# A change to a kernel

A Trainium2 kernel in raw Bass for eight cores. Each change is traced through the code before it is run; then its result is given, and at the end why.

## The inputs

From the reference program:

~~~python
kernel_name = 'mk_decoder_preln_d2_seqx_r4_1bd807'
~~~

The reference program's inputs, by name, type and shape, before any split over the cores:

~~~text
x: float32 [8, 256, 256]
ctx_1024: float32 [8, 77, 256]
mask_1x1xSxS2_fk1: float32 [1, 1, 256, 77]
L0_attn_w_qkv: float32 [768, 256]
L0_attn_b_qkv: float32 [768]
L0_attn_qn_w: float32 [16]
L0_attn_kn_w: float32 [16]
L0_attn_w_proj: float32 [256, 256]
L0_attn_b_proj: float32 [256]
L0_xattn_Wq: float32 [256, 256]
L0_xattn_Wk: float32 [256, 256]
L0_xattn_Wv: float32 [256, 256]
L0_xattn_gq: float32 [16]
L0_xattn_bq: float32 [16]
L0_xattn_gk: float32 [16]
L0_xattn_bk: float32 [16]
L0_xattn_Wo: float32 [256, 256]
L0_xattn_bo: float32 [256]
L0_ffn_centroids: float32 [16, 256]
L0_ffn_expert_biases: float32 [16]
L0_ffn_Wr: float32 [16, 256, 256]
L0_ffn_br: float32 [16, 256]
L0_ffn_Ws: float32 [2, 256, 256]
L0_ffn_bs: float32 [2, 256]
L1_attn_Wq: float32 [256, 256]
L1_attn_bq: float32 [256]
L1_attn_Wk: float32 [256, 256]
L1_attn_bk: float32 [256]
L1_attn_Wv: float32 [256, 256]
L1_attn_bv: float32 [256]
L1_attn_Wo: float32 [256, 256]
L1_attn_bo: float32 [256]
L1_attn_head_mask: float32 [16]
L1_xattn_wq_w: float32 [256, 256]
L1_xattn_wq_b: float32 [256]
L1_xattn_wk_w: float32 [256, 256]
L1_xattn_wk_b: float32 [256]
L1_xattn_wv_w: float32 [256, 256]
L1_xattn_wv_b: float32 [256]
L1_xattn_dense_w: float32 [256, 256]
L1_xattn_dense_b: float32 [256]
L1_ffn_sim_matrix: float32 [256, 8]
L1_ffn_gates: float32 [8]
L1_ffn_q_proj: float32 [8, 256, 128]
L1_ffn_k_proj: float32 [8, 256, 128]
L1_ffn_v_proj: float32 [8, 256, 128]
L1_ffn_o_proj: float32 [8, 128, 256]
~~~

## The kernel

This version passes the check below. Parts that the changes do not touch are left out, as marked.

~~~python
import numpy as np
from contextlib import ExitStack, contextmanager
import concourse.bass as bass
from concourse import mybir
# ... lines 5 to 11 stand in the diff
CORES = 8
S, C = 256, 256
SK = 77
H, DH = 16, 16
P = 128
T = S // P
CT = C // P
PARTS = 6
ROWS = PARTS * DH
HG = 4
G = H // HG
LN_EPS = 1e-5
RMS_EPS = 1e-6
SCALE = DH ** -0.5
N_ROUTED, N_ATTN = 16, 8
TILES_OF = (slice(0, 1), slice(1, 3))
# ... lines 28 to 34 stand in the diff
def wait_apart(engine):
    engine.nop(nofuse=True)
@contextmanager
def layer_block_of(nc, signals):
    with nc.Block() as block:
        yield block
    nc.clear_and_free_semaphores(signals)
    nc.all_engine_barrier()
def tile(t):
    return slice(t * P, (t + 1) * P)
def heads(g):
    return slice(g * HG, (g + 1) * HG)
Q_HIGH, K_HIGH = 0, 2
BOTH_HIGH = 2
BOTH_MIDDLE = 5
Q_MIDDLE, K_MIDDLE = 4, 1
Q_LOW, K_LOW = 3, 0
FIRST_MAXIMA, LEAD = 6, 8
def maxima_after(h):
    return range(max(FIRST_MAXIMA, h + LEAD - 1 if h else 0), min(h + LEAD, H))
def of_both(parts, t, q_block, k_block):
    v = parts[:, t, 0, :, q_block, :]
    return bass.AP(v.tensor, v.offset, [v.ap[0], (H * ROWS + (k_block - q_block) * DH, 2)] + list(v.ap[1:]))
def self_attention(nc, shared, name, wqkv, bqkv, wo, keys, gains=None, opening=None, wait_weights=None, wait_late=None, start_others=None):
    x = shared.x
    q_stack, k_stack = shared.q_stack, shared.k_stack
    with ExitStack() as ctx:
        def sb(n, shape, dt=fp32):
            return ctx.enter_context(nc.sbuf_tensor(f"{name}_{n}", shape, dt))
# ... lines 64 to 66 left out
        def signal(n):
            signals.append(nc.alloc_semaphore(f"{name}_{n}"))
            return signals[-1]
# ... lines 70 to 290 left out
        def _(act):
            def xn_transposed(t):
                act.wait_ge(xn_t_in_psum, t + 1)
                nc.scalar.activation(xn_t[:, :, tile(t)], xn_bank[t], ACT.Copy).then_inc(xn_t_done, 1)
# ... lines 295 to 303 left out
            def high(t):
                act.wait_ge(qk_ready, t + 1)
                for which, block in enumerate((Q_HIGH, K_HIGH)):
                    nc.scalar.activation(parts[:, t, which, :, block:block + 3, :],
                                         qk[:, t, which].rearrange("p (h d) -> p h d", d=DH).unsqueeze(2).broadcast_to([P, H, 3, DH]), ACT.Copy)\
                        .then_inc(high_done, 1)
            def middle_again(t):
                act.wait_ge(middle_done, t + 1)
                nc.scalar.activation(of_both(parts, t, Q_MIDDLE, K_MIDDLE), of_both(parts, t, BOTH_MIDDLE, BOTH_MIDDLE), ACT.Copy)\
                    .then_inc(middle_again_done, 1)
            def copy_k_stack(g):
                act.wait_ge(k_stack_in_psum, g + 1)
                nc.scalar.activation(k_stack[0:ROWS, heads(g), :], stack_view[0][0:ROWS], ACT.Copy).then_inc(k_stack_done, 1)
            def max_transposed(g):
                act.wait_ge(max_t_in_psum, g + 1)
                nc.scalar.activation(q_stack[ROWS:ROWS + 2 * HG, heads(g), :],
                                     max_t_view[g % 2].unsqueeze(1).broadcast_to([2 * HG, HG, S]), ACT.Copy).then_inc(max_t_done, 1)
# ... lines 321 to 358 left out
        def _(dve):
# ... lines 360 to 376 left out
            def split_rest(t):
# ... lines 378 to 380 left out
                nc.vector.tensor_tensor(rest_t, qk[:, t].rearrange(by_head, d=DH), of_both(parts, t, BOTH_HIGH, BOTH_HIGH), ALU.subtract)\
# ... lines 382 to 385 left out
                nc.vector.tensor_tensor(of_both(parts, t, Q_LOW, K_LOW), rest_t, of_both(parts, t, BOTH_MIDDLE, BOTH_MIDDLE), ALU.subtract)\
# ... lines 387 to 399 left out
            def max_parts(g):
# ... lines 401 to 403 left out
                nc.vector.tensor_tensor(neg_max_parts[:, :, g, 1], neg_max[:, :, heads(g)], neg_max_parts[:, :, g, 0], ALU.subtract)\
# ... lines 405 to 423 left out
            for t in range(T):
                nc.vector.tensor_scalar(xn[:, t], x[:, t, :], mean_var[:, t, 0:1], rstd[:, t:t + 1], ALU.subtract, ALU.mult)\
# ... lines 426 to 468 left out
class ContextKeys:
    def __init__(self, nc, shared, name, wkv, bkv=None, gain=None, offset=None, wq=None, wait=None):
        self.wait = wait
# ... lines 472 to 482 left out
    def copy(self, act, bank):
        act.wait_ge(self.in_psum, 1)
        self.nc.scalar.activation(self.shared.ctx_kv[0:SK, :], bank[0:SK, :], ACT.Copy).then_inc(self.copied, 1)
    def prepare(self, pool):
# ... lines 487 to 515 left out
        if self.wq is not None:
# ... lines 517 to 519 left out
            step(ops.tensor_tensor(wq, wq, shared.wq_sums[:, :].unsqueeze(2).broadcast_to([P, CT * H, DH]), ALU.subtract))
# ... lines 521 to 524 left out
        else:
# ... lines 526 to 528 left out
            step(ops.tensor_tensor(k, k, per_head(sums), ALU.subtract))
# ... lines 530 to 538 left out
            for part in range(C_ROWS):
                step(ops.tensor_copy(parts[:, :, ROWS + part], sums))
                if part + 1 < C_ROWS:
                    step(ops.tensor_tensor(sums, sums, parts[:, :, ROWS + part], ALU.subtract))
# ... lines 543 to 546 left out
        step(ops.tensor_tensor(k, k, block(BOTH_HIGH)[:, :, 0], ALU.subtract))
        for middle in (BOTH_MIDDLE, K_MIDDLE):
            step(ops.tensor_copy(block(middle)[:, :, 0], k))
        ops.tensor_tensor(block(K_LOW)[:, :, 0], k, block(BOTH_MIDDLE)[:, :, 0], ALU.subtract).then_inc(self.parts_done, 1)
# ... lines 551 to 560 left out
    def copy_stack(self, act, banks):
        for n in range(2):
            act.wait_ge(self.stack_in_psum, n + 1)
            self.nc.scalar.activation(self.shared.ctx_stack[0:self.rows, n * H // 2:(n + 1) * H // 2, :],
                                      self.stack_view(banks, n)[0:self.rows, :, 0:SK], ACT.Copy).then_inc(self.stack_done, 1)
def cross_attention(nc, shared, name, keys, wq, wo, bq=None, mask=None, at_end=None):
# ... lines 567 to 569 left out
    with ExitStack() as ctx:
        def sb(n, shape, dt=fp32):
            return ctx.enter_context(nc.sbuf_tensor(f"{name}_{n}", shape, dt))
# ... lines 573 to 575 left out
        def signal(n):
            signals.append(nc.alloc_semaphore(f"{name}_{n}"))
            return signals[-1]
# ... lines 579 to 776 left out
        def _(act):
            def xn_transposed(t):
                act.wait_ge(xn_t_in_psum, t + 1)
                nc.scalar.activation(xn_t[:, :, tile(t)], xn_bank[t], ACT.Copy).then_inc(xn_t_done, 1)
# ... lines 781 to 788 left out
            def high(t):
                act.wait_ge(q_done, t + 1)
                nc.scalar.activation(parts[:, t, :, Q_HIGH:Q_HIGH + 3, :], q[:, t].unsqueeze(2).broadcast_to([P, H, 3, DH]), ACT.Copy)\
                    .then_inc(high_done, 1)
            def copy_stack(g):
                act.wait_ge(stack_in_psum, g + 1)
                nc.scalar.activation(q_stack[0:ROWS, heads(g), :], stack_view[g % 2][0:ROWS], ACT.Copy).then_inc(even_stack_done, 1)
# ... lines 796 to 834 left out
        def _(dve):
# ... lines 836 to 845 left out
            def split_rest(t):
                dve.wait_ge(high_done, t + 1)
                nc.vector.tensor_tensor(rest[:, t], q[:, t], parts[:, t, :, Q_HIGH, :], ALU.subtract).then_inc(rest_done, 1)
# ... lines 849 to 852 left out
                nc.vector.tensor_tensor(parts[:, t, :, Q_LOW, :], rest[:, t], parts[:, t, :, Q_MIDDLE, :], ALU.subtract).then_inc(low_done, 1)
# ... lines 854 to 882 left out
            for t in range(T):
                nc.vector.tensor_scalar(xn[:, t], x[:, t, :], mean_var[:, t, 0:1], rstd[:, t:t + 1], ALU.subtract, ALU.mult)\
# ... lines 885 to 912 left out
                    copy_attn(g)
            for t in range(T):
                dve.wait_ge(out_in_psum, t + 1)
                nc.vector.tensor_tensor(x[:, t, :], out_bank[t], x[:, t, :], ALU.add).then_inc(x_done, 1)
            dve.wait_ge(x_done, T)
BANKS = 4
def shared_and_routed_experts(nc, shared, name, centroids, bias, wr, ws, wb):
    x = shared.x
    PAIRS = N_ROUTED // 2
    USES = PAIRS * T
    w_pair = [wr[:, :, 2 * n:2 * n + 2, :].rearrange("p a e c -> p a (e c)") for n in range(PAIRS)]
    with ExitStack() as ctx:
        def sb(n, shape, dt=fp32):
            return ctx.enter_context(nc.sbuf_tensor(f"{name}_{n}", shape, dt))
        def ps(n, shape, dt=fp32):
            return ctx.enter_context(nc.psum_tensor(f"{name}_{n}", shape, dt))
        signals = []
        def signal(n):
            signals.append(nc.alloc_semaphore(f"{name}_{n}"))
            return signals[-1]
        stats = sb("stats", [P, T, 6])
        mean_var = sb("mean_var", [P, T, 2])
        var_eps = sb("var_eps", [P, T])
# ... lines 936 to 945 stand in the diff
        neg_top = sb("neg_top", [P, T])
        exps = sb("exps", [P, T, N_ROUTED])
        total = sb("total", [P, T])
        recip = sb("recip", [P, T])
        softmax = sb("softmax", [P, T, N_ROUTED + 6])
        top = sb("top", [P, T, 8])
        best_two = sb("best_two", [P, T, 8])
        others = sb("others", [P, T, N_ROUTED + 6])
        gates = sb("gates", [P, T, 32])
        gates_t = sb("gates_t", [32, S])
        acc = un
        expert_bank = [ps(f"expert_bank{n}", [P, 2 * C]) for n in range(BANKS)]
        u_t_bank = [expert_bank[BANKS - T + t][:, 0:C].rearrange("p (c s) -> p c s", c=CT) for t in range(T)]
        logits_bank = ps("logits_bank", [P, T, N_ROUTED])
        gates_bank = ps("gates_bank", [32, S])
        shared_bank = ps("shared_bank", [P, T, C])
        constants_done = signal("constants_done")
        stats_done = signal("stats_done")
        moments_done = signal("moments_done")
        var_eps_done = signal("var_eps_done")
        rstd_done = signal("rstd_done")
# ... lines 967 to 976 stand in the diff
        logits_done = signal("logits_done")
        neg_top_done = signal("neg_top_done")
        exps_done = signal("exps_done")
        recip_done = signal("recip_done")
        softmax_done = signal("softmax_done")
        top_done = signal("top_done")
        best_two_done = signal("best_two_done")
        others_done = signal("others_done")
        gates_done = signal("gates_done")
        gates_t_in_psum = signal("gates_t_in_psum")
        gates_t_done = signal("gates_t_done")
        shared_in_psum = signal("shared_in_psum")
        expert_in_psum = signal("expert_in_psum")
        shared_added = signal("shared_added")
        first_added = signal("first_added")
        pair_added = signal("pair_added")
        block = ctx.enter_context(layer_block_of(nc, signals))
        @block.gpsimd
        def _(pool):
            constants = 0
            def constant(place, value):
                nonlocal constants
                constants += 1
                nc.gpsimd.memset(place, value).then_inc(constants_done, 1)
                pool.wait_ge(constants_done, constants)
            def low(pair):
                pool.wait_ge(w_high_done, pair + 1)
                nc.gpsimd.tensor_tensor(w_low[:, pair], w_pair[pair], w_high[:, pair].bitcast(fp32), ALU.subtract).then_inc(w_low_done, 1)
# ... lines 1005 to 1012 left out
            for pair in range(1, PAIRS):
                low(pair)
            pool.wait_ge(w_low_done, PAIRS)
        @block.tensor
        def _(pe):
            def transpose_u(t):
                pe.wait_ge(u_done, t + 1)
                for c in range(CT):
                    last = nc.tensor.transpose(u_t_bank[t][:, c, :], un[:, t, tile(c)], shared.ident[:, :])
                last.then_inc(u_t_in_psum, 1)
            def route():
                pe.wait_ge(u_t_done, T)
                for t in range(T):
                    for c in range(CT):
                        last = nc.tensor.matmul(logits_bank[:, t, :], u_t[:, c, tile(t)], centroids[:, c, :], start=(c == 0), stop=(c == CT - 1))
# ... lines 1028 to 1033 left out
            def shared_experts():
                for t in range(T):
                    for c in range(CT):
                        nc.tensor.matmul(shared_bank[:, t, :], u_t[:, c, tile(t)], ws[:, c, :], start=(t == 0 and c == 0), stop=False)
# ... lines 1038 to 1042 left out
            def experts(n):
                pair, t = n // T, n % T
                if n >= BANKS:
                    pe.wait_ge(pair_added, n - BANKS + 1)
                pe.wait_ge(u_high_done, t + 1)
                pe.wait_ge(w_high_done, pair + 1)
                products = ((u_high, w_high), (u_low, w_high), (u_high, w_low))
                for k, (u_part, w_part) in enumerate(products):
                    if k == 1:
                        pe.wait_ge(u_low_done, t + 1)
                    if k == 2:
                        pe.wait_ge(w_low_done, pair + 1)
                    for c in range(CT):
                        last = nc.tensor.matmul(expert_bank[n % BANKS][:, :], u_part[:, c, tile(t)], w_part[:, pair, c, :],
                                                start=(k == 0 and c == 0), stop=(k == len(products) - 1 and c == CT - 1))
                last.then_inc(expert_in_psum, 1)
            shared.keep_warm(expert_bank[0][:, 0:S], f"{name}_norm")
            for t in range(T):
                transpose_u(t)
            route()
            shared_experts()
            for n in range(USES):
                experts(n)
                if n == 1:
                    transpose_gates()
                if n == 2:
# ... lines 1069 to 1107 stand in the diff
                    .then_inc(logits_done, 1)
                dve.wait_ge(logits_done, 1)
                nc.vector.tensor_reduce(neg_top[:, :], logits[:, :, :], AX.X, ALU.max, negate=True).then_inc(neg_top_done, 1)
            def gate():
                dve.wait_ge(exps_done, T)
                nc.vector.reciprocal(recip[:, :], total[:, :]).then_inc(recip_done, 1)
                dve.wait_ge(recip_done, 1)
                dve.wait_ge(constants_done, 4)
                for t in range(T):
                    nc.vector.tensor_scalar(softmax[:, t, 0:N_ROUTED], exps[:, t, :], recip[:, t:t + 1], None, ALU.mult).then_inc(softmax_done, 1)
                for t in range(T):
                    dve.wait_ge(softmax_done, t + 1)
                    wait_apart(dve)
                    nc.vector.max(top[:, t, :], softmax[:, t, :]).then_inc(top_done, 1)
                dve.wait_ge(top_done, T)
                nc.vector.tensor_copy(best_two[:, :, 0:2], top[:, :, 0:2]).then_inc(best_two_done, 1)
                dve.wait_ge(best_two_done, 1)
                wait_apart(dve)
                for t in range(T):
                    nc.vector.match_replace(others[:, t, :], best_two[:, t, :], softmax[:, t, :], 0.0).then_inc(others_done, 1)
                dve.wait_ge(others_done, T)
                nc.vector.tensor_tensor(gates[:, :, 0:N_ROUTED], softmax[:, :, 0:N_ROUTED], others[:, :, 0:N_ROUTED], ALU.subtract)\
                    .then_inc(gates_done, 1)
            def add_u(t):
                nc.vector.tensor_tensor(acc[:, t, :], x[:, t, :], un[:, t, :], ALU.add).then_inc(shared_added, 1)
            def add_shared(t):
                dve.wait_ge(shared_in_psum, 1)
                dve.wait_ge(shared_added, t + 1)
                nc.vector.tensor_tensor(acc[:, t, :], shared_bank[:, t, :], acc[:, t, :], ALU.add).then_inc(shared_added, 1)
            def add_experts(n):
                e, t = 2 * (n // T), n % T
                dve.wait_ge(expert_in_psum, n + 1)
                for k in range(2):
                    if k == 1:
                        dve.wait_ge(first_added, n + 1)
                    elif n < T:
                        dve.wait_ge(shared_added, T + t + 1)
                    else:
                        dve.wait_ge(pair_added, n - T + 1)
                    dst = x[:, t, :] if n >= USES - T and k == 1 else acc[:, t, :]
                    nc.vector.scalar_tensor_tensor(dst, expert_bank[n % BANKS][:, k * C:(k + 1) * C], gates[:, t, e + k:e + k + 1],
                                                   acc[:, t, :], ALU.mult, ALU.add).then_inc((first_added, pair_added)[k], 1)
            for t in range(T):
                nc.vector.bn_stats(stats[:, t], x[:, t, :]).then_inc(stats_done, 1)
            for t in range(T):
                dve.wait_ge(stats_done, t + 1)
                wait_apart(dve)
# ... lines 1155 to 1168 stand in the diff
            dve.wait_ge(u_t_in_psum, T)
# ... lines 1170 to 1183 stand in the diff
def attention_of_experts(nc, shared, name, sim, gate, wqkv, wo, causal, store, wait_weights):
    x = shared.x
    with ExitStack() as ctx:
        def sb(n, shape, dt=fp32):
            return ctx.enter_context(nc.sbuf_tensor(f"{name}_{n}", shape, dt))
        def ps(n, shape, dt=fp32):
            return ctx.enter_context(nc.psum_tensor(f"{name}_{n}", shape, dt))
        signals = []
        def signal(n):
            signals.append(nc.alloc_semaphore(f"{name}_{n}"))
            return signals[-1]
        stats = sb("stats", [P, T, 6])
        mean_var = sb("mean_var", [P, T, 2])
        var_eps = sb("var_eps", [P, T])
        rstd = sb("rstd", [P, T])
        un = sb("un", [P, T, C])
        un_sq = sb("un_sq", [P, T, C])
        norm_sq = sb("norm_sq", [P, T])
# ... lines 1202 to 1211 stand in the diff
        sim_norm = sb("sim_norm", [P, N_ATTN])
        logits = sb("logits", [P, T, N_ATTN + 6])
        active = sb("active", [P, T, N_ATTN])
        n_active = sb("n_active", [P, T])
        inactive = sb("inactive", [P, T])
        top = sb("top", [P, T, 8])
        best_two = sb("best_two", [P, T, 8])
        others = sb("others", [P, T, N_ATTN + 6])
        fallback = sb("fallback", [P, T, N_ATTN])
        experts = sb("experts", [P, T, N_ATTN])
        gated = sb("gated", [P, T, N_ATTN])
        absent = sb("absent", [P, T, N_ATTN])
        gated_used = sb("gated_used", [P, T, N_ATTN])
        masked_logits = sb("masked_logits", [P, T, N_ATTN])
        neg_top = sb("neg_top", [P, T])
        route_exps = sb("route_exps", [P, T, N_ATTN])
        route_total = sb("route_total", [P, T])
        route_recip = sb("route_recip", [P, T])
        weights = sb("weights", [P, T, N_ATTN])
        out_weights = sb("out_weights", [P, T, N_ATTN])
        qkv = sb("qkv", [P, T, 3, P])
        qk_t = sb("qk_t", [P, 2, S])
        scores = sb("scores", [P, 3, P])
        neg_max = sb("neg_max", [P, T])
# ... lines 1236 to 1241 left out
        ring = [ps(f"ring{n}", [P, 4 * P]) for n in range(RING)]
        qk_t_bank = ps("qk_t_bank", [P, 2, S])
        route_bank = ps("route_bank", [P, 4, P])
        scores_bank = ps("scores_bank", [P, 4, P])
        attn_bank = ps("attn_bank", [P, 2, S])
        logits_bank = route_bank[:, 0, 0:T * N_ATTN].rearrange("p (t e) -> p t e", t=T)
        sim_bank = route_bank[:, 1, 0:N_ATTN]
        u_t_bank = [ring[RING - T + t][:, 0:C].rearrange("p (c s) -> p c s", c=CT) for t in range(T)]
        exps_t_bank = route_bank[:, 0:3, :]
        constants_done = signal("constants_done")
        sim_sq_done = signal("sim_sq_done")
        sim_sq_in_psum = signal("sim_sq_in_psum")
        sim_norm_sq_done = signal("sim_norm_sq_done")
        sim_norm_done = signal("sim_norm_done")
        sim_done = signal("sim_done")
        gate_done = signal("gate_done")
        stats_done = signal("stats_done")
        moments_done = signal("moments_done")
        var_eps_done = signal("var_eps_done")
        rstd_done = signal("rstd_done")
        u_done = signal("u_done")
        sq_done = signal("sq_done")
        norm_eps_done = signal("norm_eps_done")
# ... lines 1265 to 1274 stand in the diff
        logits_done = signal("logits_done")
        active_done = signal("active_done")
        n_active_done = signal("n_active_done")
        inactive_done = signal("inactive_done")
        top_done = signal("top_done")
        best_two_done = signal("best_two_done")
        others_done = signal("others_done")
        fallback_done = signal("fallback_done")
        experts_done = signal("experts_done")
        gated_done = signal("gated_done")
        absent_done = signal("absent_done")
        gated_used_done = signal("gated_used_done")
        masked_logits_done = signal("masked_logits_done")
        neg_top_done = signal("neg_top_done")
        route_exps_done = signal("route_exps_done")
        route_recip_done = signal("route_recip_done")
        weights_done = signal("weights_done")
        ring_filled = signal("ring_filled")
        ring_used = signal("ring_used")
        qk_t_in_psum = signal("qk_t_in_psum")
        qk_t_done = signal("qk_t_done")
        scores_in_psum = signal("scores_in_psum")
        scores_done = signal("scores_done")
# ... lines 1298 to 1306 left out
        PAIRS = N_ATTN // 2
        PROJECTED = T * N_ATTN
        def expert_of(t, i):
            return i if t == 0 else (PLAIN + i) % N_ATTN
        def whole(i):
            return wqkv[:, :, expert_of(1, i), :, :].rearrange("p a n d -> p a (n d)")
        block = ctx.enter_context(layer_block_of(nc, signals))
        @block.sync
        def _(sp):
            for t in range(T):
                sp.wait_ge(ring_used, PROJECTED + PAIRS * (t + 1))
                store(sp, t)
        @block.gpsimd
        def _(pool):
# ... lines 1321 to 1332 left out
            def low(i):
                pool.wait_ge(w_high_done, i + 1)
                nc.gpsimd.tensor_tensor(w_low[:, i], whole(i), w_high[:, i].bitcast(fp32), ALU.subtract).then_inc(w_low_done, 1)
# ... lines 1336 to 1348 left out
        @block.tensor
        def _(pe):
            def sim_norms():
                pe.wait_ge(sim_sq_done, 1)
                for c in range(CT):
                    last = nc.tensor.matmul(sim_bank, shared.ones[:, :], sim_sq[:, c, :], start=(c == 0), stop=(c == CT - 1))
                last.then_inc(sim_sq_in_psum, 1)
            def transpose_u(t):
                pe.wait_ge(u_done, t + 1)
                for c in range(CT):
                    last = nc.tensor.transpose(u_t_bank[t][:, c, :], un[:, t, tile(c)], shared.ident[:, :])
                last.then_inc(u_t_in_psum, 1)
            def route():
                pe.wait_ge(u_t_done, T)
                pe.wait_ge(sim_done, 1)
                for t in range(T):
                    for c in range(CT):
                        last = nc.tensor.matmul(logits_bank[:, t, :], u_t[:, c, tile(t)], sim[:, c, :], start=(c == 0), stop=(c == CT - 1))
                last.then_inc(logits_in_psum, 1)
            def project(t, i):
                use = t * N_ATTN + i
                bank = ring[use % RING][:, 0:3 * P]
                if use >= RING:
# ... lines 1372 to 1377 stand in the diff
                else:
                    split = i if t == 1 else i - PLAIN
                    pe.wait_ge(u_high_done, t + 1)
                    pe.wait_ge(w_high_done, split + 1)
                    products = ((u_high, w_high), (u_low, w_high), (u_high, w_low))
                    for k, (u_part, w_part) in enumerate(products):
                        if k == 1:
                            pe.wait_ge(u_low_done, t + 1)
                        if k == 2:
                            pe.wait_ge(w_low_done, split + 1)
                        for c in range(CT):
                            last = nc.tensor.matmul(bank, u_part[:, c, tile(t)], w_part[:, split, c, :],
                                                    start=(k == 0 and c == 0), stop=(k == len(products) - 1 and c == CT - 1))
                last.then_inc(ring_filled, 1)
            def transpose_qk(t):
                pe.wait_ge(ring_used, N_ATTN * (t + 1))
                if t == 1:
                    pe.wait_ge(qk_t_done, 1)
                for which in range(2):
                    last = nc.tensor.transpose(qk_t_bank[:, which, tile(t)], qkv[:, t, which, :], shared.ident[:, :])
                last.then_inc(qk_t_in_psum, 1)
            def attend(t):
                pe.wait_ge(qk_t_done, t + 1)
# ... lines 1401 to 1422 left out
            def output(t, pair):
                use = PROJECTED + t * PAIRS + pair
                pe.wait_ge(attn_done, t + 1)
                pe.wait_ge(ring_used, use - RING + 1)
                nc.tensor.matmul(ring[use % RING][:, :], attn_t[:, tile(t)], wo[:, 2 * pair:2 * pair + 2, :].rearrange("p a c -> p (a c)"),
# ... lines 1428 to 1456 left out
            for pair in range(PAIRS):
                output(1, pair)
        @block.scalar
        def _(act):
            def square(t):
                act.wait_ge(u_done, t + 1)
                nc.scalar.activation(un_sq[:, t, :], un[:, t, :], ACT.Square, accum_out=norm_sq[:, t:t + 1]).then_inc(sq_done, 1)
            def copy_u_t(t):
                act.wait_ge(u_t_in_psum, t + 1)
                nc.scalar.activation(u_t[:, :, tile(t)], u_t_bank[t], ACT.Copy).then_inc(u_t_done, 1)
            def exponentials_of_routes():
                act.wait_ge(neg_top_done, 1)
                for t in range(T):
                    nc.scalar.activation(route_exps[:, t, :], masked_logits[:, t, :], ACT.Exp, bias=neg_top[:, t:t + 1],
                                         accum_out=route_total[:, t:t + 1]).then_inc(route_exps_done, 1)
            def copy_qk_t(t):
                act.wait_ge(qk_t_in_psum, t + 1)
                nc.scalar.activation(qk_t[:, :, tile(t)], qk_t_bank[:, :, tile(t)], ACT.Copy).then_inc(qk_t_done, 1)
            def exponentials(t):
                act.wait_ge(max_done, t + 1)
                nc.scalar.activation(exps[:, TILES_OF[t], :], scores[:, TILES_OF[t], :], ACT.Exp, bias=neg_max[:, t:t + 1],
                                     accum_out=total[:, t:t + 1]).then_inc(exps_done, 1)
            def copy_exps_t(t):
                act.wait_ge(exps_t_in_psum, t + 1)
                nc.scalar.activation(exps_t[:, TILES_OF[t], :], exps_t_bank[:, TILES_OF[t], :], ACT.Copy).then_inc(exps_t_done, 1)
# ... lines 1482 to 1505 stand in the diff
                exponentials(t)
                copy_exps_t(t)
                copy_attn(t)
        @block.vector
        def _(dve):
            def gate_sigmoid():
                dve.wait_ge(gate_done, 1)
                nc.vector.tensor_scalar(gate[:, :], gate[:, :], 1.0, None, ALU.add).then_inc(gate_done, 1)
                dve.wait_ge(gate_done, 2)
                nc.vector.reciprocal(gate[:, :], gate[:, :]).then_inc(gate_done, 1)
                dve.wait_ge(gate_done, 3)
            def choose():
                dve.wait_ge(logits_in_psum, 1)
                dve.wait_ge(norm_done, 1)
                for t in range(T):
                    nc.vector.scalar_tensor_tensor(logits[:, t, 0:N_ATTN], logits_bank[:, t, :], norm_recip[:, t:t + 1],
                                                   gate[:, :], ALU.mult, ALU.subtract).then_inc(logits_done, 1)
                dve.wait_ge(logits_done, T)
                dve.wait_ge(constants_done, 2)
                real = logits[:, :, 0:N_ATTN]
                nc.vector.tensor_scalar(active[:, :, :], real, 0.0, None, ALU.is_gt).then_inc(active_done, 1)
                for t in range(T):
                    nc.vector.max(top[:, t, :], logits[:, t, :]).then_inc(top_done, 1)
# ... lines 1529 to 1536 left out
                for t in range(T):
                    nc.vector.match_replace(others[:, t, :], best_two[:, t, :], logits[:, t, :], 4.0).then_inc(others_done, 1)
                dve.wait_ge(others_done, T)
                nc.vector.tensor_tensor(fallback[:, :, :], others[:, :, 0:N_ATTN], real, ALU.not_equal).then_inc(fallback_done, 1)
                dve.wait_ge(fallback_done, 1)
                dve.wait_ge(inactive_done, 1)
                for t in range(T):
                    nc.vector.scalar_tensor_tensor(experts[:, t, :], fallback[:, t, :], inactive[:, t:t + 1], active[:, t, :],
                                                   ALU.mult, ALU.add).then_inc(experts_done, 1)
                dve.wait_ge(experts_done, T)
            def route_logits():
                nc.vector.tensor_scalar(gated[:, :, :], logits[:, :, 0:N_ATTN], 0.0, None, ALU.max).then_inc(gated_done, 1)
                nc.vector.tensor_scalar(absent[:, :, :], experts[:, :, :], 1.0, 1e9, ALU.subtract, ALU.mult).then_inc(absent_done, 1)
                dve.wait_ge(gated_done, 1)
                nc.vector.tensor_tensor(gated_used[:, :, :], gated[:, :, :], experts[:, :, :], ALU.mult).then_inc(gated_used_done, 1)
                dve.wait_ge(absent_done, 1)
                dve.wait_ge(gated_used_done, 1)
                nc.vector.tensor_tensor(masked_logits[:, :, :], absent[:, :, :], gated_used[:, :, :], ALU.add).then_inc(masked_logits_done, 1)
                dve.wait_ge(masked_logits_done, 1)
                nc.vector.tensor_reduce(neg_top[:, :], masked_logits[:, :, :], AX.X, ALU.max, negate=True).then_inc(neg_top_done, 1)
            def route_weights():
                dve.wait_ge(route_exps_done, T)
                nc.vector.reciprocal(route_recip[:, :], route_total[:, :]).then_inc(route_recip_done, 1)
                dve.wait_ge(route_recip_done, 1)
# ... lines 1561 to 1578 stand in the diff
                expert = experts[:, t, expert_of(t, i):expert_of(t, i) + 1]
                total_t = qkv[:, t].rearrange("p a d -> p (a d)")
                if i == 0:
                    nc.vector.tensor_scalar(total_t, ring[use % RING][:, 0:3 * P], expert, None, ALU.mult).then_inc(ring_used, 1)
                else:
                    dve.wait_ge(ring_used, use)
                    nc.vector.scalar_tensor_tensor(total_t, ring[use % RING][:, 0:3 * P], expert, total_t, ALU.mult, ALU.add)\
                        .then_inc(ring_used, 1)
            def maximum(t):
                tiles = TILES_OF[t]
                dve.wait_ge(scores_in_psum, t + 1)
                nc.vector.scalar_tensor_tensor(scores[:, tiles, :], scores_bank[:, tiles, :], P ** -0.5, causal[:, tiles, :], ALU.mult, ALU.add)\
                    .then_inc(scores_done, 1)
                dve.wait_ge(scores_done, t + 1)
                nc.vector.tensor_reduce(neg_max[:, t:t + 1], scores[:, tiles, :], AX.XY, ALU.max, negate=True).then_inc(max_done, 1)
            def weights_of_outputs(t):
                dve.wait_ge(exps_done, t + 1)
                nc.vector.reciprocal(recip[:, t:t + 1], total[:, t:t + 1]).then_inc(recip_done, 1)
                dve.wait_ge(recip_done, t + 1)
                dve.wait_ge(weights_done, T)
                nc.vector.tensor_scalar(out_weights[:, t, :], weights[:, t, :], recip[:, t:t + 1], None, ALU.mult).then_inc(out_weights_done, 1)
                dve.wait_ge(out_weights_done, t + 1)
            def add_output(t, pair):
                use = PROJECTED + t * PAIRS + pair
                bank = ring[use % RING][:, :].rearrange("p (a c) -> p a c", a=2)
                dve.wait_ge(ring_filled, use + 1)
                for k in range(2):
                    if k == 1:
                        dve.wait_ge(first_added, t * PAIRS + pair + 1)
                    elif pair >= 1:
                        dve.wait_ge(ring_used, use)
                    src = x[:, t, :] if pair == 0 and k == 0 else acc[:, t, :]
                    dst = x[:, t, :] if pair == PAIRS - 1 and k == 1 else acc[:, t, :]
                    nc.vector.scalar_tensor_tensor(dst, bank[:, k, :], out_weights[:, t, 2 * pair + k:2 * pair + k + 1], src, ALU.mult, ALU.add)\
                        .then_inc((first_added, ring_used)[k], 1)
            for t in range(T):
                nc.vector.bn_stats(stats[:, t], x[:, t, :]).then_inc(stats_done, 1)
            for t in range(T):
                dve.wait_ge(stats_done, t + 1)
                wait_apart(dve)
                nc.vector.bn_aggr(mean_var[:, t], stats[:, t]).then_inc(moments_done, 1)
            dve.wait_ge(moments_done, T)
            nc.vector.tensor_scalar(var_eps[:, :], mean_var[:, :, 1], LN_EPS, None, ALU.add).then_inc(var_eps_done, 1)
# ... lines 1622 to 1645 stand in the diff
            maximum(0)
            route_weights()
            for i in range(2, N_ATTN):
                add_projected(1, i)
            weights_of_outputs(0)
            add_output(0, 0)
            maximum(1)
            add_output(0, 1)
            add_output(0, 2)
            add_output(0, 3)
            weights_of_outputs(1)
            for pair in range(PAIRS):
                add_output(1, pair)
def decoder(nc, w, out):
    with ExitStack() as ctx:
        def sb(n, shape, dt=fp32):
            return ctx.enter_context(nc.sbuf_tensor(n, shape, dt))
        class Shared:
            pass
        shared = Shared()
        shared.x = sb("x_res", [P, T, C])
        shared.q_stack = sb("q_stack", [P, H, S], bf16)
        shared.k_stack = sb("k_stack", [P, H, S], bf16)
        shared.ident = sb("ident", [P, P])
# ... lines 1670 to 1765 left out
        class Opening:
# ... lines 1767 to 1794 left out
            def scalar(act):
# ... lines 1796 to 1798 left out
                nc.scalar.activation(rows, selection[ROWS:P, :].unsqueeze(1).unsqueeze(3).broadcast_to([P - ROWS, G, HG, S]), ACT.Copy)\
# ... lines 1800 to 1890 left out
~~~

## The check

Each version is built for the chip and then run in the instruction-level simulator with its race detector on. The run must end, and the outputs must be finite and agree with the reference within bounds. A version can fail by a data race, a semaphore race, a deadlock, NaN or inf, wrong values, a read of memory that it has not written, or a refusal by the build. The simulator fills memory that was never written with NaN and refuses most reads of bytes that still belong to an earlier tile.

## Change 1, to the kernel above

~~~diff
--- before.py
+++ after.py
@@ -5,7 +5,6 @@
 fp32 = mybir.dt.float32
 fp32r = mybir.dt.float32r
 bf16 = mybir.dt.bfloat16
-i32 = mybir.dt.int32
 ALU = mybir.AluOpType
 ACT = mybir.ActivationFunctionType
 AX = mybir.AxisListType
@@ -28,7 +27,6 @@
 NORM_EPS = 1e-12
 SK_PAD = 128
 LN_EXP_TABLES = "natural_log_exp_and_others"
-HIGH_BITS = -4096
 LEAST = float(np.finfo(np.float32).min)
 WARM = dict(a0_norm=20, a0_split=40, a0_head=2, x0_norm=14, x0_split=40, f0_norm=16,
             a1_norm=14, a1_split=10, a1_head=2, x1_norm=14, x1_split=19, x1_shift=9, x1_group=6, x1_end=6, f1_norm=20)
@@ -936,10 +934,8 @@
         rstd = sb("rstd", [P, T])
         un = sb("un", [P, T, C])
         u_t = sb("u_t", [P, CT, S])
-        u_bits = sb("u_bits", [P, CT, S])
         u_high = sb("u_high", [P, CT, S], fp32r)
         u_low = sb("u_low", [P, CT, S], fp32r)
-        w_bits = sb("w_bits", [P, 2, CT, 2 * C])
         w_high = sb("w_high", [P, PAIRS, CT, 2 * C], fp32r)
         w_low = sb("w_low", [P, PAIRS, CT, 2 * C], fp32r)
         logits = sb("logits", [P, T, N_ROUTED])
@@ -967,10 +963,8 @@
         u_done = signal("u_done")
         u_t_in_psum = signal("u_t_in_psum")
         u_t_done = signal("u_t_done")
-        u_bits_done = signal("u_bits_done")
         u_high_done = signal("u_high_done")
         u_low_done = signal("u_low_done")
-        w_bits_done = signal("w_bits_done")
         w_high_done = signal("w_high_done")
         w_low_done = signal("w_low_done")
         logits_in_psum = signal("logits_in_psum")
@@ -1069,39 +1063,30 @@
                     biases()
         @block.scalar
         def _(act):
-            def copy_w_high(pair):
-                act.wait_ge(w_bits_done, pair + 1)
-                nc.scalar.activation(w_high[:, pair], w_bits[:, pair % 2], ACT.Copy).then_inc(w_high_done, 1)
-            copy_w_high(0)
+            def round_w_high(pair):
+                nc.scalar.activation(w_high[:, pair], w_pair[pair], ACT.Copy).then_inc(w_high_done, 1)
+            round_w_high(0)
+            round_w_high(1)
             for t in range(T):
                 act.wait_ge(u_t_in_psum, t + 1)
                 nc.scalar.activation(u_t[:, :, tile(t)], u_t_bank[t], ACT.Copy).then_inc(u_t_done, 1)
             for t in range(T):
-                act.wait_ge(u_bits_done, t + 1)
-                nc.scalar.activation(u_high[:, :, tile(t)], u_bits[:, :, tile(t)], ACT.Copy).then_inc(u_high_done, 1)
-            copy_w_high(1)
+                nc.scalar.activation(u_high[:, :, tile(t)], u_t_bank[t], ACT.Copy).then_inc(u_high_done, 1)
+            round_w_high(2)
             act.wait_ge(neg_top_done, 1)
             for t in range(T):
                 nc.scalar.activation(exps[:, t, :], logits[:, t, :], ACT.Exp, bias=neg_top[:, t:t + 1], accum_out=total[:, t:t + 1])\
                     .then_inc(exps_done, 1)
             act.wait_ge(gates_t_in_psum, 1)
             nc.scalar.activation(gates_t[:, :], gates_bank[:, :], ACT.Copy).then_inc(gates_t_done, 1)
-            for pair in range(2, PAIRS):
-                copy_w_high(pair)
+            for pair in range(3, PAIRS):
+                round_w_high(pair)
         @block.vector
         def _(dve):
-            def take_w_high(pair):
-                if pair >= 2:
-                    dve.wait_ge(w_high_done, pair - 1)
-                nc.vector.tensor_scalar(w_bits[:, pair % 2].bitcast(i32), w_pair[pair].bitcast(i32), HIGH_BITS, None, ALU.bitwise_and)\
-                    .then_inc(w_bits_done, 1)
-            def split_u(t):
-                dve.wait_ge(u_t_done, t + 1)
-                nc.vector.tensor_scalar(u_bits[:, :, tile(t)].bitcast(i32), u_t[:, :, tile(t)].bitcast(i32), HIGH_BITS, None, ALU.bitwise_and)\
-                    .then_inc(u_bits_done, 1)
             def take_u_low(t):
-                dve.wait_ge(u_bits_done, t + 1)
-                nc.vector.tensor_tensor(u_low[:, :, tile(t)], u_t[:, :, tile(t)], u_bits[:, :, tile(t)], ALU.subtract).then_inc(u_low_done, 1)
+                dve.wait_ge(u_high_done, t + 1)
+                nc.vector.tensor_tensor(u_low[:, :, tile(t)], u_t[:, :, tile(t)], u_high[:, :, tile(t)].bitcast(fp32), ALU.subtract)\
+                    .then_inc(u_low_done, 1)
             def route():
                 dve.wait_ge(logits_in_psum, 1)
                 nc.vector.tensor_tensor(logits[:, :, :], logits_bank[:, :, :], bias[:, :].unsqueeze(1).broadcast_to([P, T, N_ROUTED]), ALU.add)\
@@ -1155,14 +1140,10 @@
                 nc.vector.bn_aggr(mean_var[:, t], stats[:, t]).then_inc(moments_done, 1)
             dve.wait_ge(moments_done, T)
             nc.vector.tensor_scalar(var_eps[:, :], mean_var[:, :, 1], LN_EPS, None, ALU.add).then_inc(var_eps_done, 1)
-            take_w_high(0)
             dve.wait_ge(rstd_done, 1)
             for t in range(T):
                 nc.vector.tensor_scalar(un[:, t], x[:, t, :], mean_var[:, t, 0:1], rstd[:, t:t + 1], ALU.subtract, ALU.mult)\
                     .then_inc(u_done, 1)
-            take_w_high(1)
-            for t in range(T):
-                split_u(t)
             for t in range(T):
                 take_u_low(t)
             route()
@@ -1170,14 +1151,10 @@
             for t in range(T):
                 add_u(t)
             gate()
-            take_w_high(2)
-            take_w_high(3)
             for t in range(T):
                 add_shared(t)
             for n in range(USES):
                 add_experts(n)
-                if n % T == T - 1 and 4 + n // T < PAIRS:
-                    take_w_high(4 + n // T)
             dve.wait_ge(pair_added, USES)
 RING = 4
 PLAIN = 4
@@ -1202,10 +1179,8 @@
         norm_sq_eps = sb("norm_sq_eps", [P, T])
         norm_recip = sb("norm_recip", [P, T])
         u_t = sb("u_t", [P, CT, S])
-        u_bits = sb("u_bits", [P, CT, S])
         u_high = sb("u_high", [P, CT, S], fp32r)
         u_low = sb("u_low", [P, CT, S], fp32r)
-        w_bits = sb("w_bits", [P, 2, CT, 3 * P])
         w_high = sb("w_high", [P, N_ATTN, CT, 3 * P], fp32r)
         w_low = sb("w_low", [P, N_ATTN, CT, 3 * P], fp32r)
         sim_sq = sb("sim_sq", [P, CT, N_ATTN])
@@ -1265,10 +1240,8 @@
         norm_done = signal("norm_done")
         u_t_in_psum = signal("u_t_in_psum")
         u_t_done = signal("u_t_done")
-        u_bits_done = signal("u_bits_done")
         u_high_done = signal("u_high_done")
         u_low_done = signal("u_low_done")
-        w_bits_done = signal("w_bits_done")
         w_high_done = signal("w_high_done")
         w_low_done = signal("w_low_done")
         logits_in_psum = signal("logits_in_psum")
@@ -1372,6 +1345,8 @@
                     pe.wait_ge(ring_used, use - RING + 1)
                 if t == 0 and i < PLAIN:
                     pe.wait_ge(u_t_done, t + 1)
+                    if use >= RING - T:
+                        pe.wait_ge(u_high_done, use - (RING - T) + 1)
                     for c in range(CT):
                         last = nc.tensor.matmul(bank, u_t[:, c, tile(t)], wqkv[:, c, expert_of(t, i), :, :].rearrange("p n d -> p (n d)"),
                                                 start=(c == 0), stop=(c == CT - 1))
@@ -1482,24 +1457,23 @@
             def copy_attn(t):
                 act.wait_ge(attn_in_psum, t + 1)
                 nc.scalar.activation(attn_t[:, tile(t)], attn_bank[:, 0, tile(t)], ACT.Copy).then_inc(attn_done, 1)
-            def copy_w_high(i):
-                act.wait_ge(w_bits_done, i + 1)
-                nc.scalar.activation(w_high[:, i], w_bits[:, i % 2], ACT.Copy).then_inc(w_high_done, 1)
-            def copy_u_high(t):
-                act.wait_ge(u_bits_done, t + 1)
-                nc.scalar.activation(u_high[:, :, tile(t)], u_bits[:, :, tile(t)], ACT.Copy).then_inc(u_high_done, 1)
+            def round_w_high(i):
+                nc.scalar.activation(w_high[:, i], whole(i), ACT.Copy).then_inc(w_high_done, 1)
+            def round_u_high(t):
+                nc.scalar.activation(u_high[:, :, tile(t)], u_t_bank[t], ACT.Copy).then_inc(u_high_done, 1)
             nc.scalar.activation(sim_sq[:, :, :], sim[:, :, :], ACT.Square).then_inc(sim_sq_done, 1)
             nc.scalar.activation(gate[:, :], gate[:, :], ACT.Exp, scale=-1.0).then_inc(gate_done, 1)
-            copy_w_high(0)
+            wait_weights(act)
+            round_w_high(0)
+            round_w_high(1)
             copy_u_t(0)
             copy_u_t(1)
+            for t in range(T):
+                round_u_high(t)
             square(0)
             square(1)
-            copy_w_high(1)
-            for t in range(T):
-                copy_u_high(t)
             for i in range(2, N_ATTN):
-                copy_w_high(i)
+                round_w_high(i)
             exponentials_of_routes()
             for t in range(T):
                 copy_qk_t(t)
@@ -1561,18 +1535,10 @@
                 for t in range(T):
                     nc.vector.scalar_tensor_tensor(weights[:, t, :], route_exps[:, t, :], route_recip[:, t:t + 1], experts[:, t, :],
                                                    ALU.mult, ALU.mult).then_inc(weights_done, 1)
-            def take_w_high(i):
-                if i >= 2:
-                    dve.wait_ge(w_high_done, i - 1)
-                nc.vector.tensor_scalar(w_bits[:, i % 2].bitcast(i32), whole(i).bitcast(i32), HIGH_BITS, None, ALU.bitwise_and)\
-                    .then_inc(w_bits_done, 1)
-            def take_u_high(t):
-                dve.wait_ge(u_t_done, t + 1)
-                nc.vector.tensor_scalar(u_bits[:, :, tile(t)].bitcast(i32), u_t[:, :, tile(t)].bitcast(i32), HIGH_BITS, None, ALU.bitwise_and)\
-                    .then_inc(u_bits_done, 1)
             def take_u_low(t):
-                dve.wait_ge(u_bits_done, t + 1)
-                nc.vector.tensor_tensor(u_low[:, :, tile(t)], u_t[:, :, tile(t)], u_bits[:, :, tile(t)], ALU.subtract).then_inc(u_low_done, 1)
+                dve.wait_ge(u_high_done, t + 1)
+                nc.vector.tensor_tensor(u_low[:, :, tile(t)], u_t[:, :, tile(t)], u_high[:, :, tile(t)].bitcast(fp32), ALU.subtract)\
+                    .then_inc(u_low_done, 1)
             def add_projected(t, i):
                 use = t * N_ATTN + i
                 dve.wait_ge(ring_filled, use + 1)
@@ -1622,24 +1588,15 @@
             dve.wait_ge(sim_sq_in_psum, 1)
             nc.vector.tensor_scalar(sim_norm[:, :], sim_bank, NORM_EPS ** 2, None, ALU.max).then_inc(sim_norm_sq_done, 1)
             gate_sigmoid()
-            wait_weights(dve)
-            take_w_high(0)
             dve.wait_ge(rstd_done, 1)
             for t in range(T):
                 nc.vector.tensor_scalar(un[:, t], x[:, t, :], mean_var[:, t, 0:1], rstd[:, t:t + 1], ALU.subtract, ALU.mult)\
                     .then_inc(u_done, 1)
-            take_w_high(1)
-            for t in range(T):
-                take_u_high(t)
             for t in range(T):
                 take_u_low(t)
             choose()
-            take_w_high(2)
-            take_w_high(3)
             for i in range(N_ATTN):
                 add_projected(0, i)
-                if 4 + i < N_ATTN:
-                    take_w_high(4 + i)
             route_logits()
             add_projected(1, 0)
             add_projected(1, 1)
~~~

### Trace

**Step 1. Hunks in order.**
- `i32` and `HIGH_BITS` are removed.
- Experts layer: SBUF tensors `u_bits` and `w_bits`, and signals `u_bits_done` and `w_bits_done`, are removed.
- Experts ACT: `round_w_high` reads `w_pair[pair]` directly; `u_high` is now read from PSUM `u_t_bank[t]`.
- Experts DVE: `take_w_high` and `split_u` go; `take_u_low` waits on `u_high_done` and subtracts `u_high` bitcast to fp32. The call sites of `take_w_high` go.
- Attention of experts: the same tensors and signals go. PE `project` gains a wait on `u_high_done`.
- Attention ACT: `wait_weights(act)` is added; `round_w_high` and `round_u_high` replace the copies; `square` moves after `round_u_high`.
- Attention DVE: `wait_weights(dve)` and the mask operations go.

**Step 2. PSUM reuse in the experts layer.** `u_t_bank[t]` is `expert_bank[BANKS - T + t]`, so banks 2 and 3. Could PE overwrite them before ACT's second read, `activation(u_high[:, :, tile(t)], u_t_bank[t], ACT.Copy)`?
- n=0: pair 0, t=0, bank 0; waits `u_high_done >= 1`.
- n=1: t=1, bank 1; waits for 2.
- n=2: t=0, bank 2; waits for 1, and increment 1 is the read of bank 2.
- n=3: t=1, bank 3; waits for 2, the read of bank 3.
- n=15: bank 3; also waits `pair_added >= 12`.

Both late reads precede their overwriters, through `pe.wait_ge(u_high_done, t + 1)`. Each bank is `[P, 512]` fp32, which is 2 KiB, a whole bank. PE writing bank 0 while ACT reads bank 3 is therefore no collision in the Trainium skill's PSUM terms.

**Step 3. PSUM reuse in the attention.** `u_t_bank` is `ring[2]` and `ring[3]`. `project(0, 0)` and `project(0, 1)` use banks 0 and 1 and wait only on `u_t_done`. Use 2 writes `ring[2]` without a `ring_used` wait, because `use >= RING` is false. The new lines give `u_high_done >= 2 - 2 + 1 = 1`, which is `round_u_high(0)`. Use 3 waits for 2, which is `round_u_high(1)`. Use 4 is i=4, not plain, and waits `ring_used >= 1`. All four first uses are covered. Warm-up writes are a further possible writer, but `WARM` names only `f1_norm` for this layer. Its placement is left out, though nothing suggests a warm-up between the transposes and the projections.

**Step 4. Readers of `u_t` on DVE.** `split_u` used to wait on `u_t_done`. Now `take_u_low` reads `u_t[:, :, tile(t)]` after only `dve.wait_ge(u_high_done, t + 1)`. Is the write of `u_t` ordered? ACT issues u_t(0), u_t(1), u_high(0), u_high(1). The Trainium skill's PSUM page calls ScalarE's queue strict FIFO and says an attached increment fires on its instruction's completion. u_high(0) is issued after both u_t copies, so its increment follows them if completion keeps that FIFO order. The counting wait itself, `u_high_done >= t + 1` meaning tile t, needs the same ordering. The read is ordered on that basis, although it no longer has a direct semaphore of its own. This is the thinnest point of the change.

**Step 5. `w_high` in the experts layer.** ACT starts with `round_w_high(0)` and has no wait. Who proves that `wr` has landed? In the old code the DVE function also read `w_pair[0]` with no weight wait anywhere in its printed body. PE reads `centroids` and `ws` with no weight wait in its printed lines. The loads must therefore be complete at block entry, and the preceding block ends in `nc.all_engine_barrier()`, which carries that to ACT as well as DVE. The lines that issue the load are left out.

Each pair has its own slot `w_high[:, pair]`, pairs 0 to 7 in the order 0, 1, 2, then 3 to 7, so no slot is rewritten. Pool `low(pair)` and PE wait on `w_high_done >= pair + 1`, which matches that order.

**Step 6. Weights in the attention.** `wait_weights` moves from DVE to ACT. Readers of `wqkv`:
- ACT `whole(i)` comes after `wait_weights(act)`.
- Pool `low(i)` comes after `w_high_done`.
- PE plain `project(0, i)` waits only on `u_t_done`; `copy_u_t(0)` follows the ACT wait in program order, so the wait is inherited.

DVE's `causal` and PE's `wo` come much later, behind `scores_in_psum` and `attn_done`, which depend on the same chain. The body of `wait_weights` is left out; it takes an engine as its argument.

**Step 7. Deadlock.** Experts: ACT's first three waits are `u_t_in_psum` 1 and 2, then `neg_top_done`. PE's transposes need `u_done`, which needs `rstd_done`; DVE now reaches that wait sooner. The DVE `route` needs `logits_in_psum`, which needs `u_t_done`, and DVE's preceding `take_u_low` needs `u_high_done`. ACT produces both before it waits for `neg_top_done`. No cycle.

Attention: ACT issues sim squares and the gate Exp before `wait_weights`, so `gate_sigmoid` is fed. Then come w_high(0), w_high(1), the u_t copies, u_high and the squares. `choose` needs `norm_done`, fed by `square`, which needs only `u_done`. `project(0, 2)` needs u_high(0), which needs only the transposes. For every w_high index the release now depends on fewer waits than before, so the partly hidden Pool order gains no new cycle. Every removed wait, on `w_bits_done` or `u_bits_done`, goes together with its signal.

**Step 8. Operands and build.** `u_high[:, :, tile(t)].bitcast(fp32)` keeps 4-byte elements. The Pool line `w_high[:, pair].bitcast(fp32)` shows this view in use. ACT reads fp32 PSUM and writes SBUF, which the Trainium skill's PSUM table allows. Shapes: `u_t_bank[t]` is [128, 2, 128] against `u_high[:, :, tile(t)]` [128, 2, 128]; `whole(i)` is [128, 2, 384] against `w_high[:, i]`; `w_pair` is [128, 2, 512]. Memory only shrinks. No printed line still uses a deleted name.

**Step 9. Values.** The high part was a 12-bit truncation, then copied to fp32r. Now the fp32r copy alone makes it. If the copy rounds, `u - u_high` holds the exact remainder and the three products still cover it, dropping only low times low. If the write kept full fp32, the low part would be zero and accuracy would rest on the fp32r matmul. The Trainium skill does not say how fp32r is rounded. The Pool low part subtracts the stored `w_high`, so it agrees with whatever was stored. Routing logits still use `u_t` in fp32, so expert choice does not move.

**Step 10. Semaphore clearing.** PE waits `u_high_done` to T, Pool waits `w_low_done` to PAIRS in the experts layer, and the clear sits after the block. Nothing is left in flight by the removals.

**Step 11. Forecast.** No fault was found. The riskiest new access is ACT's second read of `u_t_bank`, in a bank that PE soon reuses; it is closed by `pe.wait_ge(u_high_done, use - (RING - T) + 1)` in the attention and by `pe.wait_ge(u_high_done, t + 1)` in the experts. Remaining doubt lies in fp32r rounding and in the `u_t` read of step 4. The version is expected to pass.

Verdict before the run: it passes the check (chance of passing: 85 in 100).

### Result

The version passed the check. It also gave the right result on a Trainium2 chip.

## Why change 1 passed

A near version failed with a data race:

~~~text
PsumBankConflict: PSUM bank conflict (core 0): PE WRITE(f1_ring2) and the earlier Activation READ(f1_ring2) both use PSUM bank 2, partitions 0-31, and nothing orders them: the earlier instruction is Activation instruction #149 and engine PE is only synchronized with Activation instructions through #148.
Prior Instruction I-2959 : ACT Activation out=[dt.float32r@f1_u_high_set:[[512, 128], [256, 2], [1, 128]]] in=[dt.float32@f1_ring2_set:[[512, 128], [1, 256]], 0, 1, 0] func=ActivationFunctionType.Copy  update:S[f1_u_high_done]++1
[cut]
~~~

From that version to this one:

~~~diff
--- before.py
+++ after.py
@@ -1346,4 +1346,6 @@
                 if t == 0 and i < PLAIN:
                     pe.wait_ge(u_t_done, t + 1)
+                    if use >= RING - T:
+                        pe.wait_ge(u_high_done, use - (RING - T) + 1)
                     for c in range(CT):
                         last = nc.tensor.matmul(bank, u_t[:, c, tile(t)], wqkv[:, c, expert_of(t, i), :, :].rearrange("p n d -> p (n d)"),
~~~

The riskiest point is the second ACT read of a PSUM bank that PE soon refills. `round_u_high(t)` now reads `u_t_bank[t]`, which is `ring[2]` and `ring[3]`. `project(0, 2)` and `project(0, 3)` start new groups there, and `use >= RING` is false for both, so no `ring_used` wait holds them. The new line `pe.wait_ge(u_high_done, use - (RING - T) + 1)` asks for 1 and 2, the counts of those two reads.

The near version lacks exactly that `if` and wait. Its message names PE writing `f1_ring2` against Activation #149, whose output is `f1_u_high_set`, with PE synchronized only through #148. The latter is likely `copy_u_t(1)`, issued just before `round_u_high(0)` and known to PE from `route`'s wait for T.

In the kernel before the change, `u_high` came from SBUF `u_bits`, so `u_t_done` covered the last PSUM read. In the experts layer every use already waits for `u_high_done >= t + 1`, before banks 2 and 3 are rewritten at n = 2 and 3.

The deciding rule, that a PE write and an ACT read of one bank and quadrant must be ordered, comes from the message and the PSUM page alike.

The trace in hindsight. Step 3 decided it, computing waits of 1 and 2 for uses 2 and 3.

Step 6 is false in "PE plain `project(0, i)` waits only on `u_t_done`": i = 2 and 3 also wait for `u_high_done` 1 and 2, as step 3 has it. Its conclusion stands.

Step 7 is false in "Every removed wait, on `w_bits_done` or `u_bits_done`, goes together with its signal": the DVE waits on `w_high_done` in `take_w_high` and on `u_t_done` in `split_u` and `take_u_high` went too, while those two signals stay. A removed wait cannot close a cycle, so the conclusion on deadlock stands.

Step 5's "must therefore be complete at block entry" is an inference from left-out load lines. Step 6 rests on the unseen body of `wait_weights`, and step 3 on unseen warm-up placement. The pass shows no fault in the simulator there. Step 4's ordering and step 9's rounding also met the check; the chip result was right, though how fp32r rounds stays unshown.

To carry over. When a change adds a later read of a PSUM bank, check that the next PE write into that bank is ordered after that read, for instance by a wait for its own increment, including first ring uses that skip the reuse wait.
